# First-chunk residual rotation accumulated in PSUM, with statistics taken there, finer waits on the normalised tiles, and rearranged PE keep-warm matmuls

A Trainium2 kernel in raw Bass, reviewed for correctness before it was run.

## The reference

~~~python
import numpy as np
import jax
import jax.numpy as jnp
def _softmax(x, axis=-1):
    return jax.nn.softmax(x, axis=axis)
def _gelu(x):
    return jax.nn.gelu(x, approximate=True)
def _silu(x):
    return jax.nn.silu(x)
def _sigmoid(x):
    return jax.nn.sigmoid(x)
def _layernorm(x, axis=-1, eps=1e-05):
    m = jnp.mean(x, axis=axis, keepdims=True)
    v = jnp.var(x, axis=axis, keepdims=True)
    return (x - m) / jnp.sqrt(v + eps)
def _scatter_add(tgt, idx, src, axis=0):
    return tgt.at[idx].add(src)
def _segment_sum(src, seg, n):
    return jax.ops.segment_sum(src, seg, n)
kernel_name = 'mk_cond_seq_d2_seqx_r4_29cc88'
def setup_inputs(seed: int=0):
    np.random.seed(seed)
    _w = jnp.asarray
    def _rec_inputs():
        import jax
        import jax.numpy as jnp
        _rk = jax.random.key(seed)
        x = -0.0003482 + 1 * jax.random.normal(jax.random.fold_in(_rk, 1), (2, 1024, 288), jnp.float32)
        _lenS = 1024 - jax.random.randint(jax.random.fold_in(_rk, 7), (2,), 0, max(1, 1024 // 4) + 1, jnp.int32)
        _lenS2 = 1024 - jax.random.randint(jax.random.fold_in(_rk, 8), (2,), 0, max(1, 1024 // 4) + 1, jnp.int32)
        cond_1152 = 0.00257642 + 1.0011 * jax.random.normal(jax.random.fold_in(_rk, 11), (2, 288), jnp.float32)
        return (x, cond_1152)
    x, cond_1152 = _rec_inputs()
    def _L0_cond_setup():
        import jax, jax.numpy as jnp
        import numpy as np
        from jax.scipy.linalg import expm
        N, D, COND_DIM = (288, 64, 288)
        B, T = (16, 256)
        def _rotation(cond, W, b):
            v = jax.nn.silu(cond) @ W.T + b
            iu, ju = jnp.triu_indices(D, k=1)
            A = jnp.zeros((cond.shape[0], D, D), dtype=v.dtype)
            A = A.at[:, iu, ju].set(v).at[:, ju, iu].set(-v)
            return expm(A)
        key = jax.random.key(seed)
        k1, k2, k3, k4, k5 = jax.random.split(key, 5)
        x = jax.random.normal(k1, (B, T, N), dtype=jnp.float32)
        cond = jax.random.normal(k2, (B, COND_DIM), dtype=jnp.float32)
        P = jax.random.normal(k3, (N, D), dtype=jnp.float32)
        n_skew = D * (D - 1) // 2
        bound = 1.0 / np.sqrt(COND_DIM)
        W = jax.random.uniform(k4, (n_skew, COND_DIM), minval=-bound, maxval=bound, dtype=jnp.float32)
        b = jax.random.uniform(k5, (n_skew,), minval=-bound, maxval=bound, dtype=jnp.float32)
        return {'x': x, 'cond': cond, 'P': P, 'W': W, 'b': b}
    _L0_cond_all = _L0_cond_setup()
    _L0_cond_in = {k: v for k, v in _L0_cond_all.items() if k in ('P', 'W', 'b')}
    del _L0_cond_all
    def _L1_cond_setup():
        import jax, jax.numpy as jnp
        import numpy as np
        N, T, D, H = (32, 256, 288, 16)
        DH = D // H
        MLP = int(D * 4.0)
        EPS = 1e-06
        def _layernorm(x):
            m = jnp.mean(x, axis=-1, keepdims=True)
            v = jnp.var(x, axis=-1, keepdims=True)
            return (x - m) * jax.lax.rsqrt(v + EPS)
        def _modulate(x, shift, scale):
            return x * (1.0 + scale[:, None, :]) + shift[:, None, :]
        def _attention(x, qkv_w, qkv_b, proj_w, proj_b):
            n, t, d = x.shape
            scale = DH ** (-0.5)
            qkv = x @ qkv_w + qkv_b
            qkv = qkv.reshape(n, t, 3, H, DH)
            q, k, v = (qkv[:, :, 0], qkv[:, :, 1], qkv[:, :, 2])
            attn = jnp.einsum('nthd,ntkd->nthk', q * scale, k)
            attn = jax.nn.softmax(attn, axis=-1)
            out = jnp.einsum('nthk,ntkd->nthd', attn, v)
            out = out.transpose(0, 2, 1, 3).reshape(n, t, d)
            return out @ proj_w + proj_b
        def _mlp(x, fc1_w, fc1_b, fc2_w, fc2_b):
            h = jax.nn.gelu(x @ fc1_w + fc1_b, approximate=False)
            return h @ fc2_w + fc2_b
        key = jax.random.key(seed)
        ks = jax.random.split(key, 14)
        s = 0.02
        return {'x': jax.random.normal(ks[0], (N, T, D), jnp.float32), 'c': jax.random.normal(ks[1], (N, D), jnp.float32), 'qkv_w': jax.random.normal(ks[2], (D, 3 * D), jnp.float32) * s, 'qkv_b': jax.random.normal(ks[3], (3 * D,), jnp.float32) * s, 'proj_w': jax.random.normal(ks[4], (D, D), jnp.float32) * s, 'proj_b': jax.random.normal(ks[5], (D,), jnp.float32) * s, 'fc1_w': jax.random.normal(ks[6], (D, MLP), jnp.float32) * s, 'fc1_b': jax.random.normal(ks[7], (MLP,), jnp.float32) * s, 'fc2_w': jax.random.normal(ks[8], (MLP, D), jnp.float32) * s, 'fc2_b': jax.random.normal(ks[9], (D,), jnp.float32) * s, 'ada_w': jax.random.normal(ks[10], (D, 6 * D), jnp.float32) * s, 'ada_b': jax.random.normal(ks[11], (6 * D,), jnp.float32) * s}
    _L1_cond_all = _L1_cond_setup()
    _L1_cond_in = {k: v for k, v in _L1_cond_all.items() if k in ('qkv_w', 'qkv_b', 'proj_w', 'proj_b', 'fc1_w', 'fc1_b', 'fc2_w', 'fc2_b', 'ada_w', 'ada_b')}
    del _L1_cond_all
    return {'x': x, 'cond_1152': cond_1152, 'L0_cond_P': _L0_cond_in['P'], 'L0_cond_W': _L0_cond_in['W'], 'L0_cond_b': _L0_cond_in['b'], 'L1_cond_qkv_w': _L1_cond_in['qkv_w'], 'L1_cond_qkv_b': _L1_cond_in['qkv_b'], 'L1_cond_proj_w': _L1_cond_in['proj_w'], 'L1_cond_proj_b': _L1_cond_in['proj_b'], 'L1_cond_fc1_w': _L1_cond_in['fc1_w'], 'L1_cond_fc1_b': _L1_cond_in['fc1_b'], 'L1_cond_fc2_w': _L1_cond_in['fc2_w'], 'L1_cond_fc2_b': _L1_cond_in['fc2_b'], 'L1_cond_ada_w': _L1_cond_in['ada_w'], 'L1_cond_ada_b': _L1_cond_in['ada_b']}
def reference(x, cond_1152, L0_cond_P, L0_cond_W, L0_cond_b, L1_cond_qkv_w, L1_cond_qkv_b, L1_cond_proj_w, L1_cond_proj_b, L1_cond_fc1_w, L1_cond_fc1_b, L1_cond_fc2_w, L1_cond_fc2_b, L1_cond_ada_w, L1_cond_ada_b):
    import jax
    import jax.numpy as jnp
    def _L0_cond_ref(x, cond, P, W, b):
        import jax, jax.numpy as jnp
        import numpy as np
        from jax.scipy.linalg import expm
        N, D, COND_DIM = (288, 64, 288)
        B, T = (16, 256)
        def _rotation(cond, W, b):
            v = jax.nn.silu(cond) @ W.T + b
            iu, ju = jnp.triu_indices(D, k=1)
            A = jnp.zeros((cond.shape[0], D, D), dtype=v.dtype)
            A = A.at[:, iu, ju].set(v).at[:, ju, iu].set(-v)
            return expm(A)
        U, _ = jnp.linalg.qr(P)
        R = _rotation(cond, W, b)
        z = jnp.einsum('btn,nd->btd', x, U)
        z_rot = jnp.einsum('btd,bde->bte', z, R)
        x_rot = x + jnp.einsum('btd,nd->btn', z_rot - z, U)
        return x_rot
    def _L1_cond_ref(x, c, qkv_w, qkv_b, proj_w, proj_b, fc1_w, fc1_b, fc2_w, fc2_b, ada_w, ada_b):
        import jax, jax.numpy as jnp
        import numpy as np
        N, T, D, H = (32, 256, 288, 16)
        DH = D // H
        MLP = int(D * 4.0)
        EPS = 1e-06
        def _layernorm(x):
            m = jnp.mean(x, axis=-1, keepdims=True)
            v = jnp.var(x, axis=-1, keepdims=True)
            return (x - m) * jax.lax.rsqrt(v + EPS)
        def _modulate(x, shift, scale):
            return x * (1.0 + scale[:, None, :]) + shift[:, None, :]
        def _attention(x, qkv_w, qkv_b, proj_w, proj_b):
            n, t, d = x.shape
            scale = DH ** (-0.5)
            qkv = x @ qkv_w + qkv_b
            qkv = qkv.reshape(n, t, 3, H, DH)
            q, k, v = (qkv[:, :, 0], qkv[:, :, 1], qkv[:, :, 2])
            attn = jnp.einsum('nthd,ntkd->nthk', q * scale, k)
            attn = jax.nn.softmax(attn, axis=-1)
            out = jnp.einsum('nthk,ntkd->nthd', attn, v)
            out = out.transpose(0, 2, 1, 3).reshape(n, t, d)
            return out @ proj_w + proj_b
        def _mlp(x, fc1_w, fc1_b, fc2_w, fc2_b):
            h = jax.nn.gelu(x @ fc1_w + fc1_b, approximate=False)
            return h @ fc2_w + fc2_b
        ada = jax.nn.silu(c) @ ada_w + ada_b
        shift_msa, scale_msa, gate_msa, shift_mlp, scale_mlp, gate_mlp = jnp.split(ada, 6, axis=1)
        x = x + gate_msa[:, None, :] * _attention(_modulate(_layernorm(x), shift_msa, scale_msa), qkv_w, qkv_b, proj_w, proj_b)
        x = x + gate_mlp[:, None, :] * _mlp(_modulate(_layernorm(x), shift_mlp, scale_mlp), fc1_w, fc1_b, fc2_w, fc2_b)
        return x
    x = _L0_cond_ref(x, cond_1152, L0_cond_P, L0_cond_W, L0_cond_b)
    x = _L1_cond_ref(x, cond_1152, L1_cond_qkv_w, L1_cond_qkv_b, L1_cond_proj_w, L1_cond_proj_b, L1_cond_fc1_w, L1_cond_fc1_b, L1_cond_fc2_w, L1_cond_fc2_b, L1_cond_ada_w, L1_cond_ada_b)
    return x
_drawn_inputs = setup_inputs
def setup_inputs(seed=0):
    import zlib
    import numpy as np
    out = dict(_drawn_inputs(seed))
    spreads = {}
    factors = {'L1_cond_qkv_w': 8.0,
     'L1_cond_qkv_b': 8.0,
     'L1_cond_proj_w': 8.0,
     'L1_cond_proj_b': 22.1,
     'L1_cond_fc1_b': 64.0,
     'L1_cond_fc2_b': 23.03,
     'L1_cond_ada_b': 8.0,
     'L1_cond_fc1_w': 3.713,
     'L1_cond_fc2_w': 3.361}
    for name, (base, spread) in spreads.items():
        noise = np.random.default_rng([zlib.crc32(name.encode()), seed]).standard_normal(out[name].shape)
        drawn = base * np.exp(spread * noise) if base else spread * noise
        out[name] = jnp.asarray(drawn.astype(out[name].dtype))
    for name, factor in factors.items():
        out[name] = (out[name] * factor).astype(out[name].dtype)
    return out
~~~

## The kernel before

This version passed the check below.

Parts that the change does not touch are left out, as marked.

~~~python
from contextlib import ExitStack
import concourse.bass as bass
from concourse import mybir
F32 = mybir.dt.float32
F16 = mybir.dt.float16
ALU = mybir.AluOpType
ACT = mybir.ActivationFunctionType
AX = mybir.AxisListType
B, T, D = 2, 1024, 288
R = 64
H, DH = 16, 18
MLP = 4 * D
P = 128
NT = B * T // P
CH = 512
NCH = B * T // CH
TPC = CH // P
BLK = ((0, 128), (128, 128), (256, 32))
NF = MLP // P
NSKEW = R * (R - 1) // 2
WTILES = 16
WROWS = NSKEW // WTILES
SQUARINGS = 16
FINE = 64.0
EPS = 1e-6
def build(nc, x, c, pmat, wskew, bskew, qkv_w, qkv_b, proj_w, proj_b, fc1_w, fc1_b, fc2_w, fc2_b, ada_w, ada_b, out):
    with ExitStack() as ctx:
        def sb(name, shape, dt=F32):
            return ctx.enter_context(nc.sbuf_tensor(name, shape, dt))
        def sem(name):
            return ctx.enter_context(nc.semaphore(name))
        psum = ctx.enter_context(nc.psum_tensor("psum", [P, 8, 512], F32))
        bank = [psum[:, i, :] for i in range(8)]
        X = sb("X", [P, NT, D])
        big = sb("big", [P, 22528])
        WL = big[0:WROWS, 0:WTILES * D].rearrange("p (t n) -> p t n", t=WTILES)
        o = WTILES * D
        ZT = big[:, 0:T]
        ROT = big[:, T:T + D]
        AD = big[:, T + D:T + 3 * D].rearrange("p (g n) -> p g n", g=2)
        ADA = big[:, o:o + 18 * D].rearrange("p (b n) -> p b n", b=3)
        o += 18 * D
        SWP = big[:, o:o + 3 * D].rearrange("p (b n) -> p b n", b=3)
# ... lines 44 to 46 left out
        JUNK = big[0:WROWS, o:o + 4 * D].rearrange("p (a n) -> p a n", a=4)
# ... lines 48 to 50 left out
        XT = big[:, 22528 - 3 * B * T:22528].rearrange("p (b t) -> p b t", b=3)
        stage = sb("stage", [P, 18 * D])
        SWQ = stage[:, 0:9 * D].rearrange("p (b n) -> p b n", b=3)
        SW2 = stage[:, 9 * D:18 * D].rearrange("p (b n) -> p b n", b=NF)
        WQ = sb("WQ", [P, 5, 3 * D], F16)
        WP = sb("WP", [P, 5, D], F16)
# ... lines 57 to 59 left out
        GATE = sb("GATE", [P, 2, B, D])
        MOD = sb("MOD", [P, 4, 3, B])
# ... lines 62 to 77 left out
        VR = part(WROWS, 2, B, WTILES)
        BR = part(WROWS, WTILES)
        ADAB = part(1, 6 * D)
        below = part(P, R + 2)
        lowrow = sb("lowrow", [P, 1])
        TWO = part(R, R)
        II = part(P, P)
        PS = part(P, 3, R)
        PT2 = part(P, D)
        CT = part(P, 3, B)
        SC = part(P, 3, 3, B)
        GA = part(P, 2 * R + 2)
        RI = part(P, R + 2)
        SG = part(P, R)
        RHO = part(R, R)
        ROWS = part(P, 4, R + 1)
        CO = part(P, R + 2)
        DJ = part(R, R)
        dg = part(R, 8)
        V2 = part(P, R)
        UP = part(R, B, R)
        NEGI = part(P, R)
        XX = part(P, 2 * R)
        YY = part(P, 2, 2 * R)
# ... lines 102 to 105 left out
        GATEB = scratch[0:1, o:o + 2 * D].rearrange("p (g n) -> p g n", g=2)
        SC32 = scratch[:, o + 2 * D:o + 2 * D + 96].rearrange("p (b n) -> p b n", b=3)
        ST = sb("ST", [P, 2, 8, NT])
        MV = sb("MV", [P, 2, NT, 2])
        BN = sb("BN", [P, 2, 6])
        FOUR = sb("FOUR", [1, P], F16)
        SELV = sb("SELV", [P, DH], F16)
        ident16 = sb("ident16", [P, P], F16)
        MX = sb("MX", [P, NCH, 64])
        MRT = sb("MRT", [64, NCH, P], F16)
        RD = sb("RD", [P, 2, 2, 16])
        o = 0
        DX = D + 64
        XN = scratch[:, o:o + 2 * TPC * DX].rearrange("p (a t n) -> p a t n", a=2, t=TPC)
        o += 2 * TPC * DX
        T32 = scratch[:, o:o + 2 * CH].rearrange("p (a n) -> p a n", a=2)
        VG = scratch[:, 0:4 * CH].rearrange("p (a c g d) -> p a c g d", a=2, c=2, g=16)
        o += 2 * CH
        OT = [scratch[:, o + a_ * 5 * CH // 2:o + a_ * 5 * CH // 2 + CH] for a_ in range(2)]
        HT = scratch[:, o:o + 5 * CH].bitcast(F16).rearrange("p (a s n) -> p a s n", a=2, s=5)
        o += 5 * CH
        HV = scratch[:, o:o + 8 * D].bitcast(F16).rearrange("p (a h s d) -> p a h s d", a=8, h=H, s=2)
        assert o + 8 * D <= 4 * 2112 + 2 * D
        HQ = stage[:, 0:4096].bitcast(F16).rearrange("p (a w h c) -> p a w h c", a=TPC, w=2, h=H)
        TOK = scratch[:, 9312:9320]
        QKT = [big[:, 14336:22528].bitcast(F16).rearrange("p (w c) -> p w c", w=2),
               big[:, 0:8192].bitcast(F16).rearrange("p (w c) -> p w c", w=2)]
        VT = big[:, 8192:12288].bitcast(F16)
        E = big[:, 12288:12288 + 4 * CH].rearrange("p (a c n) -> p a c n", a=2, c=2)
        AO = stage[:, 0:NT * D].rearrange("p (b a e c d) -> p b a e c d", b=B, a=8, e=2, c=8)
        GT = [big[:, 0:NF * CH].bitcast(F16).rearrange("p (s f n) -> p s f n", s=2, f=NF),
              big[:, NF * CH:2 * NF * CH].bitcast(F16).rearrange("p (s f n) -> p s f n", s=2, f=NF)]
        G32 = big[:, 2 * NF * CH:2 * NF * CH + 2 * CH].rearrange("p (a n) -> p a n", a=2)
        YT = big[:, 2 * (NF + 1) * CH:2 * (NF + 1) * CH + 6 * D].rearrange("p (a n) -> p a n", a=6)
        vd = nc.dram_tensor("skew_entries", [B, NSKEW], F32, kind="Internal").ap()
# ... lines 141 to 166 left out
        xn_ready, tr_ready, t32_ready, cast_done, split_done = (
            sem(n) for n in ("xn_ready", "tr_ready", "t32_ready", "cast_done", "split_done"))
        qk_ready, qk_high, qk_low = sem("qk_ready"), sem("qk_high"), sem("qk_low")
        att_const = sem("att_const")
# ... lines 171 to 178 left out
        fc1_ready, gelu_sb, g_high, g_low = sem("fc1_ready"), sem("gelu_sb"), sem("g_high"), sem("g_low")
        fc2_ready, y_mul, y_ready = sem("fc2_ready"), sem("y_mul"), sem("y_ready")
        y_out = [sem(f"y_out{i}") for i in range(6)]
        xn_main = sem("xn_main")
        vg_clear, ot_ready, o_turned = sem("vg_clear"), sem("ot_ready"), sem("o_turned")
        PIV = [bank[0], bank[1]]
        SPREAD = [bank[2], bank[5]]
        FILL = [bank[3], bank[4]]
        EXPM = bank[6]
        MISC = bank[7]
        TWOP, BELOW, IIP, ROTP = MISC[R:P, 0:R], MISC[:, 2 * R:3 * R + 2], bank[2][:, 0:2 * R], bank[5]
        UPPER, LOWER = slice(0, R), slice(R, P)
        BRP = SPREAD[1][0:WROWS, D:D + WTILES]
        work = ["P'", (0, 0), (0, 1), (0, 2), (2, 0), (2, 1), (2, 2), (1, 0), (1, 1), (1, 2), (3, 0), (3, 1), (3, 2),
                "ada 0", (0, 3), (1, 3), "mod"]
        ADA_ROWS = ((0, 1, 3, 4), (2, 5))
        FG = len(work)
        work.append("ada 1")
        NFILL = FG + 5
        XDONE = [work.index((i + 2, 2)) + 1 for i in range(2)]
        pieces = []
        for n, w in enumerate(work[:FG]):
            pieces += [(n, p_) for p_ in range({"P'": 6, "mod": 3}.get(w, 4 if w[0] == "a" else 6 if w[1] == 3 else 4))]
        last_piece = {n: i for i, (n, _) in enumerate(pieces)}
        ROWS_AT = 4
        PRELUDE, KEEP = 2, 320
        LAG = 2
        EXP_AT = 44
        piece_at, k, room = [], 7, 2
        for n, _ in pieces:
            alone = work[n] == "ada 0" or work[n] in ((0, 3), (1, 3))
            if alone and room == 1:
                k += 1
            piece_at.append(k)
            room -= 1
            if alone or not room:
                k, room = k + 1, 2
        def skew_now(k):
            n = B * (k - 7) if k < 12 else 5 + k - 7
            return range(n, min(n + (2 if k < 12 else 1), B * WTILES)) if k >= 7 else range(0)
        V_END = 33
        NEXP = 3 + SQUARINGS
        LAST = max(piece_at[-1] + 3, EXP_AT + NEXP + 3, R + 1)
        assert sum(len(skew_now(k)) for k in range(V_END + 1)) == B * WTILES
        assert all(piece_at[last_piece[work.index((i, 3))]] >= V_END for i in range(2))
        TURN1_AT = 4
        TURN_AT = (2, 4, 6)
        def modulated(n):
            return n if n < NCH else n - NCH
        TRB = [bank[0], bank[1]]
        QB = [bank[2], bank[5], bank[6]]
        MXB, VB, PO = [bank[3], bank[4]], [bank[2], bank[7]], [bank[5], bank[6]]
        SB = [[bank[0], bank[1]], MXB]
        OB = VB
        FB = [bank[2], bank[3], bank[4]]
        YB = [bank[5], bank[6]]
        PARTS = ((0, 0, P), (1, 1, P), (2, 0, P), (3, 1, P), (0, 2, P), (1, 3, P), (4, 4, 98))
        TILES = (0, 2, 1, 3)
        NQ = 3 * TPC
        UB, CB = [bank[2], bank[5]], [bank[6], bank[7]]
        UNITS = 16 * B
        QSCALE = 8.0
        MROW = 16.0
        MASK = (240.0, -60000.0)
        HALVES = 3 * DH
        MROWS = HALVES + 8
# ... lines 245 to 253 left out
        JOB = {j: i for i, j in enumerate(jobs)}
        AHEAD = {24 + 3 * s_ // 2: s_ for s_ in range(16)}
        LATER = {st: 1 for st in range(16)}
        ROWS_LATER = {8: 2, 16: 3}
        PAIRED = 18
        DVE_AT = 17
        GATE_AT = 1
        NSLOT = 6 * 2 * NCH + 7 + 4
# ... lines 262 to 267 left out
        NORMS = [(0, TPC * n, TPC) for n in range(NCH)] + [(1, 8 * b, 8) for b in range(B)]
# ... lines 269 to 275 left out
        def _(sp):
# ... lines 277 to 279 left out
            for b, (r0, n) in enumerate(BLK):
                sp.dma_start(CT[0:n, b, :], c[:, r0:r0 + n].rearrange("b p -> p b"), allow_slow_non_contiguous=True).then_inc(in_c, 16)
            sp.dma_start(BR, bskew.rearrange("(p t) -> p t", p=WROWS)).then_inc(in_br, 16)
            sp.dma_start(WL, wskew.rearrange("(p t) n -> p t n", p=WROWS)).then_inc(in_w, 16)
# ... lines 284 to 305 left out
            for i in range(0, R - 1, 2):
                at, rows = i * (2 * R - 1 - i) // 2, min(2, R - 1 - i)
                src = bass.AP(tensor=vd.tensor, offset=vd.offset + at, ap=[[R - 2 - i, rows], [NSKEW, B], [1, R - 1 - i]])
                sp.dma_start(UP[i:i + rows, :, i + 1:R], src, allow_slow_non_contiguous=True).then_inc(up_in, 16)
            def max_row(n):
                if n < 2:
                    sp.wait_ge(col_done, JOB[("max", n)] + 1)
                else:
                    sp.wait_ge(mr_ready, n - 1)
# ... lines 315 to 326 left out
        def _(pool):
# ... lines 328 to 365 left out
            for src, dst, n, s_ in ((SWQ, WQ, 3 * D, in_wq), (SWP, WP, D, in_wp), (SW1, W1, MLP, in_w1)):
# ... lines 367 to 373 left out
                chain(pool.tensor_scalar(dst[r, 4, :], dst[r, 4, :], lowrow[r, :], None, ALU.mult))
                pool.tensor_tensor(dst[r, 4, :], src[r, 2, :], dst[r, 4, :], ALU.add).then_inc(weights, 1)
            pool.wait_ge(in_w2, 32)
            chain(pool.tensor_scalar(SW2, SW2, FINE, None, ALU.mult))
# ... lines 378 to 392 left out
            for t in range(NT):
                pool.wait_ge(proj_mul, t + 1)
                pool.tensor_tensor(X[:, t, :], X[:, t, :], YT[:, t % 6, :], ALU.add).then_inc(x_mid, 1)
        @block.tensor
        def _(pe):
            def clock(out, left, cols):
                pe.matmul(out[:, 0:cols], left, left[:, 0:1].broadcast_to([P, cols]), start=True, stop=True)
            pe.wait_ge(dense, 1)
# ... lines 401 to 407 left out
            pe.matmul(TWOP, ident[0:R, 0:R], TWO, start=True, stop=True)
            pe.matmul(BELOW, ident[:, :], below[:, :], start=True, stop=True).then_inc(two_ready, 1)
            clock(FILL[1], XX[:, :], KEEP)
            def filler(n, p_):
                f = FILL[n % 2]
                if p_ == 0 and n >= 2:
                    pe.wait_ge(fill_done, n - 1)
                if work[n] == "P'":
                    h, b = divmod(p_, 3)
                    r0, k = BLK[b]
                    mm = pe.matmul(f[R * h:R * h + R, r0:r0 + k], PS[0:k, b, :], ident[0:k, 0:k], start=True, stop=True)
                elif work[n] == "mod":
                    if p_ == 0:
                        pe.wait_ge(fill_done, work.index("ada 0") + 1)
                    r0, k = BLK[p_]
                    mm = pe.transpose(f[0:k, P * p_:P * p_ + P], AD[:, 0, r0:r0 + k], ident[:, :])
# ... lines 424 to 442 left out
                else:
                    i = work[n][0]
                    if p_ == 0:
                        pe.wait_ge(fill_done, XDONE[i])
                    q, b = divmod(p_, 3)
                    r0, k = BLK[b]
# ... lines 449 to 454 left out
            def gate(n):
                f = MISC
                pe.wait_ge(fill_done, n)
                g, b = divmod(n - FG - 1, 2)
                row = 32 * g + b
                pe.matmul(f[:, 0:D], ident[0:R, row:row + 1].broadcast_to([R, P]), AD[0:R, 1, :], start=True, stop=True).then_inc(fill_ready, 1)
            def skew_matrix():
                pe.wait_ge(consts, 2)
# ... lines 463 to 469 left out
            def exp_step(n):
# ... lines 471 to 474 left out
                for h in range(2):
                    cols = slice(R * h, R * h + R)
                    for b in range(B):
                        g = slice(R * b, R * b + R)
                        lhs = (XX if n < 3 else src)[g, R - R * h:2 * R - R * h]
                        mm = pe.matmul(EXPM[g, cols], lhs, src[g, cols], start=True, stop=True)
                mm.then_inc(exp_psum, 1)
            for k in range(LAST):
                j = k - LAG
                out = PIV[k % 2][LOWER, 0:R + 1]
                if 2 <= k <= R:
                    pe.wait_ge(row_ready, k - 1)
                if 0 <= j < R - 1:
                    pe.matmul(out, ident[LOWER, R + j:R + j + 1].broadcast_to([R, R]), ROWS[LOWER, j % 4, :], start=True, stop=False)
                if k < R:
                    pe.wait_ge(new, k + 2)
                    pe.matmul(PIV[k % 2][UPPER, 0:R + 1], ident[UPPER, k:k + 1].broadcast_to([R, R]), GA[UPPER, k:R + k + 1],
                              start=True, stop=True).then_inc(piv_row, 1)
                if 0 <= j < R - 1:
                    if k == LAG:
                        pe.wait_ge(consts, 2)
                    pe.wait_ge(new, k + 2)
                    pe.matmul(out, NEGI[LOWER, j:j + 1].broadcast_to([R, R]), GA[LOWER, k:R + k + 1], start=False, stop=False)
                    pe.wait_ge(a_sign, j + 1)
                    pe.matmul(out, SG[LOWER, j:j + 1].broadcast_to([R, R]), GA[LOWER, k:R + k + 1],
                              start=False, stop=True).then_inc(a_row, 1)
                if k < R:
                    clock(EXPM if k < EXP_AT else SPREAD[1], ident[:, :], KEEP)
                if 0 <= k - EXP_AT - 2 < NEXP:
                    exp_step(k - EXP_AT - 2)
                for i, (n, p_) in enumerate(pieces):
                    if piece_at[i] == k:
                        filler(n, p_)
                if k == ROWS_AT:
                    pe.wait_ge(silu, 1)
                for i in range(2 * (k - ROWS_AT), 2 * (k - ROWS_AT) + 2):
                    if 0 <= i < 6:
                        b, kb = divmod(i, 3)
                        r0, n = BLK[kb]
                        mm = pe.matmul(SPREAD[b][:, r0:r0 + n], SC32[0:n, kb, b:b + 1].broadcast_to([n, P]), ident[0:n, 0:n],
                                       start=True, stop=True)
                        if i == 5:
                            pe.wait_ge(in_br, 16)
                            mm = pe.matmul(BRP, ident[0:WROWS, 0:WROWS], BR, start=True, stop=True)
                        if kb == 2:
                            mm.then_inc(row_psum, 1)
                if k == EXP_AT:
                    skew_matrix()
            for p_ in range(3):
                filler(FG, p_)
            pe.wait_ge(basis, 2)
            pe.wait_ge(exp_sb, NEXP + 1)
            last = YY[:, NEXP % 2, :]
            for b in range(B):
                g = slice(R * b, R * b + R)
                mm = pe.matmul(EXPM[g, 0:R], last[g, R:2 * R], V2[g, :], start=True, stop=True)
            mm.then_inc(rot_psum, 1)
            filler(FG, 3)
            pe.wait_ge(rot_sb, 1)
            for b in range(B):
                g = slice(R * b, R * b + R)
                mm = pe.matmul(ROTP[g, 0:R], T1[g, :], V2[g, :], start=True, stop=True)
            mm.then_inc(rot_psum, 1)
            clock(SPREAD[0], ident[:, :], 3 * R)
            pe.wait_ge(rot_sb, 2)
            for b in range(B):
                g = slice(R * b, R * b + R)
                mm = pe.matmul(PIV[0][g, 0:D], NTs[g, :], PT2[g, :], start=True, stop=True)
            mm.then_inc(rot_psum, 1)
            clock(SPREAD[0], ident[:, :], KEEP)
            pe.wait_ge(rot_sb, 3)
            pe.wait_ge(fill_done, FG)
            def delta(t):
                if t == FG % 2:
                    pe.wait_ge(fill_done, FG + 1)
                if t >= 2:
                    pe.wait_ge(x_rot, t - 1)
                b, a = divmod(t, 8)
                g = slice(R * b, R * b + R)
                pe.matmul(FILL[t % 2][:, 0:D], ZT[g, P * a:P * a + P], ROT[g, :], start=True, stop=True).then_inc(delta_ready, 1)
            def turn(n, blocks=(0, 1, 2)):
                attended = NCH <= n < 2 * NCH
                if attended:
                    pe.wait_ge(o_norm, 8 * ((n - NCH) // 2 + 1))
                else:
                    pe.wait_ge(xn_ready, modulated(n) + 1)
                for b in blocks:
                    r0, k = BLK[b]
                    idx = 3 * n + b
                    if idx >= 2:
                        pe.wait_ge(split_done if NCH <= (idx - 2) // 3 < 2 * NCH else cast_done, idx - 1)
                    f = TRB[idx % 2]
                    for j in range(TPC):
                        cols = slice(P * j, P * j + P)
                        rows = 96 if b == 2 else P
                        if n < NCH:
                            mm = pe.matmul(f[0:rows, cols], XN[:, n % 2, j, r0:r0 + rows], order[:, :], start=True, stop=True)
                            continue
                        if not attended:
                            mm = pe.transpose(f[0:rows, cols], XN[:, n % 2, j, r0:r0 + rows], ident[:, :])
                            continue
                        at = D * (TPC * (n - NCH) + j) + r0
                        if b < 2:
                            mm = pe.transpose(f[:, cols], stage[:, at:at + P], ident[:, :])
                        else:
                            for g in range(3):
                                mm = pe.matmul(f[32 * g:32 * g + 32, cols], stage[:, at:at + 32], ident[:, :], start=True, stop=True)
                    mm.then_inc(tr_ready, 1)
            def maxima(s_):
                if s_ % 4 == 0:
                    pe.wait_ge(col_done, JOB[(s_ // 4, 1, 3)] + 1)
                if s_ == 0:
                    pe.wait_ge(x_rot, NT)
                else:
                    pe.wait_ge(mx_used, s_)
# ... lines 590 to 607 left out
            def job(i):
                if i == 0:
                    pe.wait_ge(att_const, 1)
                    pe.wait_ge(fill_done, NFILL)
                if i >= 2:
                    pe.wait_ge(col_done, i - 1)
# ... lines 614 to 621 left out
                else:
                    for hh in range(4):
                        for c_ in range(2):
                            mm = pe.matmul(out[R * c_:R * c_ + R, P * hh:P * hh + P], HQ[:, 2 * (pr % 2) + c_, w, 4 * q + hh, :],
                                           ident16[:, :], start=True, stop=True)
                mm.then_inc(col_ready, 1)
            def qkv(gu):
                n, i, a, w = unit(gu)
                if gu % NQ == 0:
                    pe.wait_ge(split_done, 3 * n + 3)
                    if n == 0:
                        pe.wait_ge(weights, 2)
                        pe.wait_ge(ht_ones, 2)
                if gu >= 2:
                    pe.wait_ge(qk_low, gu - 1)
                for p_, (a_, w_, r) in enumerate(PARTS):
                    mm = pe.matmul(UB[gu % 2][:, 0:D], HT[0:r, n % 2, a_, P * a:P * a + P], WQ[0:r, w_, D * w:D * w + D],
                                   start=(p_ == 0), stop=(p_ == 6))
                mm.then_inc(qk_ready, 1)
            for t in range(TPC + 2):
                delta(t)
                clock(SPREAD[0], ident[:, :], 2 * P)
            for _ in range(6):
                clock(SPREAD[0], ident[:, :], 2 * P)
            turn(0)
            for t in range(TPC + 2, 2 * TPC):
                delta(t)
            for gu in range(NSLOT):
                n, m = divmod(gu, NQ)
                if n < NCH:
                    if m in TURN_AT and n + 1 < NCH:
                        turn(n + 1, (TURN_AT.index(m),))
                    qkv(gu)
                for i in slots.get(gu, ()):
                    job(i)
                if gu in AHEAD:
                    maxima(AHEAD[gu])
                if m % 2 and m < 2 * TPC and n + 2 < NCH:
                    delta(TPC * (n + 2) + m // 2)
                if GATE_AT <= gu < GATE_AT + 4:
                    gate(FG + 1 + gu - GATE_AT)
            def scores(s_):
                if s_ % 8 == 0:
# ... lines 665 to 793 left out
        def _(act):
            act.wait_ge(in_c, 48)
            act.activation(SC[:, 0], CT[:, :, :], ACT.Exp, scale=-1.0).then_inc(silu_e, 1)
            def fill_out(n):
# ... lines 798 to 817 left out
                else:
# ... lines 819 to 822 left out
                    else:
                        act.wait_ge(v_all, 1)
                        cp = act.copy(ZT[:, CH * i:CH * i + CH], f[:, :])
                cp.then_inc(fill_done, 1)
            for k in range(LAST + 1):
                if k < R - 1:
# ... lines 829 to 831 left out
                    act.wait_ge(new, k + 3)
                    act.activation(ROWS[LOWER, k % 4, :], PIV[k % 2][UPPER, 0:R + 1], ACT.Copy, scale=RHO[:, k:k + 1]).then_inc(row_ready, 1)
                for n, i in last_piece.items():
                    if piece_at[i] == k - 1:
                        fill_out(n)
                if k == EXP_AT:
                    act.wait_ge(skew_psum, 1)
                    for h in range(2):
                        act.mul(XX[:, R * h:R * h + R], EXPM[:, 0:R], (1 - 2 * h) * 2.0 ** -SQUARINGS).then_inc(skew_ready, 1)
            act.wait_ge(diag, 1)
            act.activation(dg[:, 2:3], dg[:, 0:1], ACT.Sqrt, scale=1.0).then_inc(root, 1)
# ... lines 843 to 889 left out
            def job_out(i):
                act.wait_ge(col_ready, i + 1)
                src = CB[i % 2]
                if jobs[i][0] == "max":
                    act.mul(MRT[:, jobs[i][1], :], src[0:64, 0:P], 1.0 / MROW).then_inc(col_done, 1)
                    return
                pr, w, q = jobs[i]
                if pr == NCH:
                    act.wait_ge(x_rot, NT)
                if w == 2:
                    act.copy(columns(VT, 16 * pr, q)[0:R + 2 * DH], src[0:R + 2 * DH, :].rearrange("p (h v m) -> p h v m", h=4, v=16)).then_inc(col_done, 1)
                else:
                    act.copy(columns(QKT[pr // 4][:, w, :], 16 * (pr % 4), q), src.rearrange("p (h v m) -> p h v m", h=4, v=16)).then_inc(col_done, 1)
            norm_root(0)
            turn_out(0, 0)
            norm_root(1)
            for gu in range(NSLOT):
                n, m = divmod(gu, NQ)
                if n < NCH:
                    if m in TURN_AT and n + 1 < NCH:
                        turn_out(n + 1, 0, (TURN_AT.index(m),))
                    high(gu)
                for i in slots.get(gu, ()):
                    job_out(i)
                if GATE_AT <= gu < GATE_AT + 4:
                    fill_out(FG + 1 + gu - GATE_AT)
                if m == NQ - 1 and n + 2 < NCH:
                    norm_root(n + 2)
            def exponentials(s_):
                act.wait_ge(s_ready, s_ + 1)
                if s_ >= 2:
                    act.wait_ge(pv_ready, s_ - 1)
                act.activation(E[:, s_ % 2, :, :], psum[:, 3:5, :] if s_ > PAIRED and s_ % 2 else psum[:, 0:2, :], ACT.Exp, scale=DH ** -0.5 / (QSCALE * QSCALE)).then_inc(exp_done, 1)
            def v_out(w):
                act.wait_ge(vg_psum, w + 1)
# ... lines 925 to 931 left out
            def values_out(w):
# ... lines 933 to 935 left out
                for c_ in range(2):
                    act.copy(OT[c_], PO[c_]).then_inc(ot_ready, 1)
            def v_late_out(w, q):
                act.wait_ge(vcol_ready, 4 * (w - 4) + q + 1)
# ... lines 940 to 975 left out
        def _(dve):
# ... lines 977 to 980 left out
            dve.wait_ge(gram, 1)
            dve.tensor_copy(GA[UPPER, 0:R], EXPM[0:R, 0:R]).then_inc(new, 1)
            def silu_cond():
                dve.wait_ge(silu_e, 1)
                dve.tensor_scalar(SC[:, 1], SC[:, 0], 1.0, None, ALU.add).then_inc(silu_e, 1)
                dve.wait_ge(silu_e, 2)
                dve.reciprocal(SC[:, 2], SC[:, 1]).then_inc(silu_e, 1)
# ... lines 988 to 1020 left out
            for k in range(LAST):
                j = k - LAG
                if k <= R:
# ... lines 1024 to 1026 left out
                    if k >= LAG:
                        dve.wait_ge(a_row, j + 1)
                    dve.reciprocal(RI[at, k:k + 1], PIV[k % 2][at, 0:1]).then_inc(piv_inv, 1)
                    dve.wait_ge(piv_inv, k + 1)
                    dve.scalar_tensor_tensor(out=CO[at, k:k + 1], in0=GA[at, k:k + 1], scalar=RI[at, k:k + 1], in1=BELOW[at, k:k + 1],
                                             op0=ALU.mult, op1=ALU.mult).then_inc(coef, 1)
                    dve.wait_ge(coef, k + 1)
                    dve.scalar_tensor_tensor(out=GA[at, k + 1:R + k + 1], in0=PIV[k % 2][at, 1:R + 1], scalar=CO[at, k:k + 1],
                                             in1=GA[at, k + 1:R + k + 1], op0=ALU.mult, op1=ALU.add).then_inc(new, 1)
                    dve.wait_ge(new, k + 3)
                    if j >= 0:
# ... lines 1038 to 1041 left out
                if k == V_END:
                    dve.wait_ge(v_sum, B * WTILES)
                    dve.tensor_tensor(VR[:, 1], VR[:, 0], BRP.unsqueeze(1).broadcast_to([WROWS, B, WTILES]), ALU.add).then_inc(v_all, 1)
                if -1 <= k - EXP_AT - 2 < NEXP:
                    exp_out(k - EXP_AT - 2)
                if k == R - 1:
                    dve.wait_ge(piv_inv, R)
                    dve.tensor_tensor_reduce(DJ, RI[UPPER, 0:R], ident[0:R, 0:R], 0.25, 0.0, ALU.mult, ALU.add, dg[:, 0:1]).then_inc(diag, 1)
            dve.wait_ge(root, 1)
            dve.reciprocal(dg[:, 3:4], dg[:, 2:3]).then_inc(root, 1)
            dve.wait_ge(a_sign, R)
            dve.tensor_reduce(dg[:, 1:2], SG[LOWER, :], AX.X, ALU.add).then_inc(diag, 1)
            dve.wait_ge(root, 2)
            dve.tensor_scalar(dg[:, 4:5], dg[:, 3:4], dg[:, 0:1], dg[:, 2:3], ALU.mult, ALU.add).then_inc(root, 1)
            dve.wait_ge(root, 3)
            dve.wait_ge(diag, 2)
            dve.scalar_tensor_tensor(out=dg[:, 5:6], in0=dg[:, 1:2], scalar=1.0, in1=dg[:, 4:5], op0=ALU.subtract, op1=ALU.mult).then_inc(root, 1)
            dve.wait_ge(root, 4)
            dve.wait_ge(new, R + 2)
            dve.tensor_scalar(V2[UPPER, :], GA[UPPER, R:2 * R], dg[:, 5:6], None, ALU.mult).then_inc(basis, 1)
            dve.wait_ge(rot_psum, 1)
            dve.tensor_copy(T1[:, :], EXPM[:, 0:R]).then_inc(rot_sb, 1)
            dve.wait_ge(rot_psum, 2)
            dve.tensor_copy(NTs[:, :], ROTP[:, 0:R]).then_inc(rot_sb, 1)
            dve.wait_ge(rot_psum, 3)
            dve.tensor_copy(ROT[:, :], PIV[0][:, 0:D]).then_inc(rot_sb, 1)
            def stat(l, t):
                idx = NT * l + t
                if t >= 2 or l:
                    dve.wait_ge(bn_s, 2 * idx - 2)
                dve.bn_stats(BN[:, t % 2, :], X[:, t, :]).then_inc(bn_s, 1)
                dve.wait_ge(bn_s, 2 * idx + 1)
                dve.bn_aggr(MV[:, l, t, :], BN[:, t % 2, :]).then_inc(bn_s, 1)
            def norm_scales(q):
                l, t0, k = NORMS[q]
                s_ = ST[:, l, :, t0:t0 + k]
                dve.wait_ge(bn_s, 2 * (NT * l + t0 + k))
                dve.tensor_scalar(s_[:, 0, :], MV[:, l, t0:t0 + k, 1], EPS, None, ALU.add).then_inc(stats, 1)
                dve.wait_ge(root2, q + 1)
                dve.wait_ge(stats, q + 1)
                dve.reciprocal(s_[:, 2, :], s_[:, 1, :]).then_inc(scales, 1)
                dve.wait_ge(scales, 5 * q + 1)
                dve.tensor_tensor(s_[:, 3, :], s_[:, 2, :], s_[:, 2, :], ALU.mult).then_inc(scales, 1)
                dve.wait_ge(scales, 5 * q + 2)
                dve.tensor_tensor(s_[:, 4, :], s_[:, 3, :], s_[:, 0, :], ALU.mult).then_inc(scales, 1)
                dve.wait_ge(scales, 5 * q + 3)
                dve.tensor_scalar(s_[:, 5, :], s_[:, 4, :], -0.5, 1.5, ALU.mult, ALU.add).then_inc(scales, 1)
                dve.wait_ge(scales, 5 * q + 4)
                dve.tensor_tensor(s_[:, 6, :], s_[:, 5, :], s_[:, 2, :], ALU.mult).then_inc(scales, 1)
                dve.wait_ge(scales, 5 * q + 5)
            def source(n, l):
                if n >= 2:
                    dve.wait_ge(tr_ready, 3 * n - 3)
                for j in range(TPC):
                    t = TPC * (n % NCH) + j
                    dve.tensor_scalar(XN[:, n % 2, j, 0:D], X[:, t, :], MV[:, l, t, 0:1], ST[:, l, 6, t:t + 1],
                                      ALU.subtract, ALU.mult).then_inc(xn_main, 1)
                dve.wait_ge(xn_main, TPC * (modulated(n) + 1))
                dve.tensor_copy(XN[:, n % 2, :, D:DX].rearrange("p t (a c) -> p t a c", a=2),
                                XN[:, n % 2, :, D - 32:D].unsqueeze(2).broadcast_to([P, TPC, 2, 32])).then_inc(xn_ready, 1)
            def split(n, blocks=(0, 1, 2)):
                for b in blocks:
# ... lines 1104 to 1111 left out
                    else:
                        dve.wait_ge(t32_ready, 3 * modulated(n) + b + 1)
                        dve.tensor_tensor(low, T32[rows, idx % 2, :], high, ALU.subtract).then_inc(split_done, 1)
            def maximum(s_):
                dve.wait_ge(mx_ready, s_ + 1)
                n, u = divmod(s_, 8)
                dve.tensor_reduce(MX[:, n, :].rearrange("p (c g) -> p c g", c=2)[:, :, 4 * u:4 * u + 4],
                                  psum[:, 3:5, :].rearrange("p a (g c) -> p a g c", g=4), AX.X, ALU.max,
                                  negate=True).then_inc(mx_used, 1)
            def ones_rows(n):
                for a_ in range(2):
                    dve.memset(HT[96:P, a_, 4, :], FINE).then_inc(ht_ones, 1)
                dve.wait_ge(ht_ones, 2 * n + 2)
            def rotated(t):
                dve.wait_ge(delta_ready, t + 1)
                dve.tensor_tensor(X[:, t, :], FILL[t % 2][:, 0:D], X[:, t, :], ALU.add).then_inc(x_rot, 1)
                if t >= 1:
                    dve.wait_ge(x_rot, t)
                    if t % TPC:
                        stat(0, t - 1)
                if t % TPC == TPC - 1:
                    dve.wait_ge(x_rot, t + 1)
                    stat(0, t)
            for t in range(TPC):
                rotated(t)
            norm_scales(0)
            dve.wait_ge(fill_done, FG)
            source(0, 0)
            for t in range(TPC, TPC + 2):
                rotated(t)
            split(0)
            for t in range(TPC + 2, 2 * TPC):
                rotated(t)
            ones_rows(0)
            norm_scales(1)
            source(1, 0)
            def low(gu):
                n, i, a, w = unit(gu)
                dve.wait_ge(qk_high, gu + 1)
                src = UB[gu % 2][:, 0:D].rearrange("p (h d) -> p h d", h=H)
                if w == 2:
                    hi, lo = HV[:, 4 * (n % 2) + i, :, 0, :], HV[:, 4 * (n % 2) + i, :, 1, :]
                else:
                    hi = HQ[:, i, w, :, 0:DH]
                    lo = HQ[:, i, w, :, 2 * DH:3 * DH] if w else HQ[:, i, w, :, DH:2 * DH]
                dve.scalar_tensor_tensor(out=lo, in0=src, scalar=QSCALE / (FINE * FINE), in1=hi,
                                         op0=ALU.mult, op1=ALU.subtract).then_inc(qk_low, 1)
            for gu in range(NSLOT):
                n, m = divmod(gu, NQ)
                if n < NCH:
                    if m in TURN_AT and n + 1 < NCH:
                        split(n + 1, (TURN_AT.index(m),))
                    low(gu)
                if gu in AHEAD:
                    maximum(AHEAD[gu])
                if m % 2 and m < 2 * TPC and n + 2 < NCH:
                    rotated(TPC * (n + 2) + m // 2)
                if m == NQ - 1 and n + 2 < NCH:
# ... lines 1170 to 1235 left out
            def gelu_split(n):
                c_ = n - 2 * NCH
                for m in range(NF):
# ... lines 1239 to 1242 left out
                    if m == 0 and c_ >= 2:
                        dve.wait_ge(fc2_ready, TPC * (c_ - 1))
                    dve.tensor_scalar(GT[c_ % 2][:, 0, m, :], G32[:, idx % 2, :], FINE, None, ALU.mult).then_inc(g_high, 1)
                    dve.wait_ge(g_high, idx + 1)
                    dve.scalar_tensor_tensor(out=GT[c_ % 2][:, 1, m, :], in0=G32[:, idx % 2, :], scalar=FINE,
                                             in1=GT[c_ % 2][:, 0, m, :], op0=ALU.mult, op1=ALU.subtract).then_inc(g_low, 1)
            def result(n):
                for j in range(TPC):
# ... lines 1251 to 1255 left out
                    dve.wait_ge(y_mul, t + 1)
                    dve.tensor_tensor(YT[:, t % 6, :], YT[:, t % 6, :], X[:, t, :], ALU.add).then_inc(y_ready, 1)
            for n in range(2 * NCH, 3 * NCH):
                gelu_split(n)
# ... lines 1260 to 1264 left out
_INS = ["x", "cond_1152", "L0_cond_P", "L0_cond_W", "L0_cond_b", "L1_cond_qkv_w", "L1_cond_qkv_b", "L1_cond_proj_w",
        "L1_cond_proj_b", "L1_cond_fc1_w", "L1_cond_fc1_b", "L1_cond_fc2_w", "L1_cond_fc2_b", "L1_cond_ada_w", "L1_cond_ada_b"]
def kernel(**inputs):
# ... lines 1268 to 1273 left out
    for name in _INS:
        a = _np.ascontiguousarray(inputs[name])
        arrays[f"in_{name}_dram"] = a
        args.append(nc.dram_tensor(f"in_{name}_dram", a.shape, _mybir.dt.from_np(a.dtype), kind="ExternalInput").ap())
    args.append(nc.dram_tensor("out_0_dram", (2, 1024, 288), _mybir.dt.float32, kind="ExternalOutput").ap())
# ... lines 1279 to 1282 left out
~~~

## The change

For the first four token tiles, the PE preloads X into a PSUM bank through an identity matmul while it would otherwise run filler clocks, then accumulates the rotation delta on top. The rotated tile is therefore complete in PSUM: DVE takes its LayerNorm statistics straight from the bank while ACT copies it back to X, which shortens the path to the first normalisation. The transposes then start per tile on `xn_main` instead of waiting for the whole chunk. Keep-warm matmuls are dropped from steps that already carry enough work, and the later ones move to a free bank.

~~~diff
--- before.py
+++ after.py
@@ -187,8 +187,9 @@
         EXPM = bank[6]
         MISC = bank[7]
         TWOP, BELOW, IIP, ROTP = MISC[R:P, 0:R], MISC[:, 2 * R:3 * R + 2], bank[2][:, 0:2 * R], bank[5]
         UPPER, LOWER = slice(0, R), slice(R, P)
+        XB = [bank[2], bank[3], bank[7], bank[4]]
         BRP = SPREAD[1][0:WROWS, D:D + WTILES]
         work = ["P'", (0, 0), (0, 1), (0, 2), (2, 0), (2, 1), (2, 2), (1, 0), (1, 1), (1, 2), (3, 0), (3, 1), (3, 2),
                 "ada 0", (0, 3), (1, 3), "mod"]
         ADA_ROWS = ((0, 1, 3, 4), (2, 5))
@@ -203,14 +204,16 @@
         ROWS_AT = 4
         PRELUDE, KEEP = 2, 320
         LAG = 2
         EXP_AT = 44
-        piece_at, k, room = [], 7, 2
+        piece_at, k, room, full = [], 7, 2, set(range(ROWS_AT, ROWS_AT + 3))
         for n, _ in pieces:
             alone = work[n] == "ada 0" or work[n] in ((0, 3), (1, 3))
             if alone and room == 1:
                 k += 1
             piece_at.append(k)
+            if alone:
+                full.add(k)
             room -= 1
             if alone or not room:
                 k, room = k + 1, 2
         def skew_now(k):
@@ -497,12 +500,12 @@
                     pe.matmul(out, NEGI[LOWER, j:j + 1].broadcast_to([R, R]), GA[LOWER, k:R + k + 1], start=False, stop=False)
                     pe.wait_ge(a_sign, j + 1)
                     pe.matmul(out, SG[LOWER, j:j + 1].broadcast_to([R, R]), GA[LOWER, k:R + k + 1],
                               start=False, stop=True).then_inc(a_row, 1)
-                if k < R:
-                    clock(EXPM if k < EXP_AT else SPREAD[1], ident[:, :], KEEP)
                 if 0 <= k - EXP_AT - 2 < NEXP:
                     exp_step(k - EXP_AT - 2)
+                if k < R and k not in full:
+                    clock(EXPM if k < EXP_AT else SPREAD[1], ident[:, :], KEEP)
                 for i, (n, p_) in enumerate(pieces):
                     if piece_at[i] == k:
                         filler(n, p_)
                 if k == ROWS_AT:
@@ -519,8 +522,14 @@
                         if kb == 2:
                             mm.then_inc(row_psum, 1)
                 if k == EXP_AT:
                     skew_matrix()
+            def kept(t):
+                if t == 1:
+                    pe.wait_ge(fill_done, FG)
+                if t == 3:
+                    pe.wait_ge(fill_done, FG + 1)
+                pe.matmul(XB[t][:, 0:D], ident[:, :], X[:, t, :], start=True, stop=False)
             for p_ in range(3):
                 filler(FG, p_)
             pe.wait_ge(basis, 2)
             pe.wait_ge(exp_sb, NEXP + 1)
@@ -534,31 +543,29 @@
             for b in range(B):
                 g = slice(R * b, R * b + R)
                 mm = pe.matmul(ROTP[g, 0:R], T1[g, :], V2[g, :], start=True, stop=True)
             mm.then_inc(rot_psum, 1)
-            clock(SPREAD[0], ident[:, :], 3 * R)
+            kept(0)
             pe.wait_ge(rot_sb, 2)
             for b in range(B):
                 g = slice(R * b, R * b + R)
                 mm = pe.matmul(PIV[0][g, 0:D], NTs[g, :], PT2[g, :], start=True, stop=True)
             mm.then_inc(rot_psum, 1)
-            clock(SPREAD[0], ident[:, :], KEEP)
+            kept(1)
             pe.wait_ge(rot_sb, 3)
-            pe.wait_ge(fill_done, FG)
             def delta(t):
-                if t == FG % 2:
-                    pe.wait_ge(fill_done, FG + 1)
-                if t >= 2:
-                    pe.wait_ge(x_rot, t - 1)
+                if t == TPC:
+                    pe.wait_ge(bn_s, 2 * TPC)
+                if t >= TPC:
+                    pe.wait_ge(x_rot, max(t - 1, TPC))
                 b, a = divmod(t, 8)
                 g = slice(R * b, R * b + R)
-                pe.matmul(FILL[t % 2][:, 0:D], ZT[g, P * a:P * a + P], ROT[g, :], start=True, stop=True).then_inc(delta_ready, 1)
+                out = XB[t] if t < TPC else FILL[t % 2]
+                pe.matmul(out[:, 0:D], ZT[g, P * a:P * a + P], ROT[g, :], start=t >= TPC, stop=True).then_inc(delta_ready, 1)
             def turn(n, blocks=(0, 1, 2)):
                 attended = NCH <= n < 2 * NCH
                 if attended:
                     pe.wait_ge(o_norm, 8 * ((n - NCH) // 2 + 1))
-                else:
-                    pe.wait_ge(xn_ready, modulated(n) + 1)
                 for b in blocks:
                     r0, k = BLK[b]
                     idx = 3 * n + b
                     if idx >= 2:
@@ -566,8 +573,12 @@
                     f = TRB[idx % 2]
                     for j in range(TPC):
                         cols = slice(P * j, P * j + P)
                         rows = 96 if b == 2 else P
+                        if b == 0 and not attended:
+                            pe.wait_ge(xn_main, TPC * modulated(n) + j + 1)
+                        if b == 2 and not attended:
+                            pe.wait_ge(xn_ready, modulated(n) + 1)
                         if n < NCH:
                             mm = pe.matmul(f[0:rows, cols], XN[:, n % 2, j, r0:r0 + rows], order[:, :], start=True, stop=True)
                             continue
                         if not attended:
@@ -637,13 +648,17 @@
                 for p_, (a_, w_, r) in enumerate(PARTS):
                     mm = pe.matmul(UB[gu % 2][:, 0:D], HT[0:r, n % 2, a_, P * a:P * a + P], WQ[0:r, w_, D * w:D * w + D],
                                    start=(p_ == 0), stop=(p_ == 6))
                 mm.then_inc(qk_ready, 1)
-            for t in range(TPC + 2):
+            for t in range(TPC):
+                if t >= 2:
+                    kept(t)
                 delta(t)
-                clock(SPREAD[0], ident[:, :], 2 * P)
-            for _ in range(6):
-                clock(SPREAD[0], ident[:, :], 2 * P)
+            for _ in range(3):
+                clock(PIV[1], ident[:, :], 2 * P)
+            for t in range(TPC, TPC + 2):
+                delta(t)
+                clock(PIV[1], ident[:, :], 2 * P)
             turn(0)
             for t in range(TPC + 2, 2 * TPC):
                 delta(t)
             for gu in range(NSLOT):
@@ -899,8 +914,11 @@
                 if w == 2:
                     act.copy(columns(VT, 16 * pr, q)[0:R + 2 * DH], src[0:R + 2 * DH, :].rearrange("p (h v m) -> p h v m", h=4, v=16)).then_inc(col_done, 1)
                 else:
                     act.copy(columns(QKT[pr // 4][:, w, :], 16 * (pr % 4), q), src.rearrange("p (h v m) -> p h v m", h=4, v=16)).then_inc(col_done, 1)
+            for t in range(TPC):
+                act.wait_ge(delta_ready, t + 1)
+                act.copy(X[:, t, :], XB[t][:, 0:D]).then_inc(x_rot, 1)
             norm_root(0)
             turn_out(0, 0)
             norm_root(1)
             for gu in range(NSLOT):
@@ -1064,13 +1082,13 @@
             dve.wait_ge(rot_psum, 2)
             dve.tensor_copy(NTs[:, :], ROTP[:, 0:R]).then_inc(rot_sb, 1)
             dve.wait_ge(rot_psum, 3)
             dve.tensor_copy(ROT[:, :], PIV[0][:, 0:D]).then_inc(rot_sb, 1)
-            def stat(l, t):
+            def stat(l, t, tile=None):
                 idx = NT * l + t
                 if t >= 2 or l:
                     dve.wait_ge(bn_s, 2 * idx - 2)
-                dve.bn_stats(BN[:, t % 2, :], X[:, t, :]).then_inc(bn_s, 1)
+                dve.bn_stats(BN[:, t % 2, :], X[:, t, :] if tile is None else tile).then_inc(bn_s, 1)
                 dve.wait_ge(bn_s, 2 * idx + 1)
                 dve.bn_aggr(MV[:, l, t, :], BN[:, t % 2, :]).then_inc(bn_s, 1)
             def norm_scales(q):
                 l, t0, k = NORMS[q]
@@ -1132,18 +1150,20 @@
                 if t % TPC == TPC - 1:
                     dve.wait_ge(x_rot, t + 1)
                     stat(0, t)
             for t in range(TPC):
-                rotated(t)
+                dve.wait_ge(delta_ready, t + 1)
+                stat(0, t, XB[t][:, 0:D])
             norm_scales(0)
             dve.wait_ge(fill_done, FG)
+            dve.wait_ge(x_rot, TPC)
             source(0, 0)
             for t in range(TPC, TPC + 2):
                 rotated(t)
+            ones_rows(0)
             split(0)
             for t in range(TPC + 2, 2 * TPC):
                 rotated(t)
-            ones_rows(0)
             norm_scales(1)
             source(1, 0)
             def low(gu):
                 n, i, a, w = unit(gu)
~~~

## The check

The check is the build for the chip, then a run in the instruction-level simulator with its race detector on. The run must end, and the outputs must be finite and agree with the reference within bounds. The ways it can end:

A. it passes
B. a data race: two accesses to the same memory (SBUF, PSUM or DRAM) that nothing orders, a PSUM bank conflict among them
C. a semaphore race: a wait that different increments can meet, or an increment or clear that is not ordered with a wait and can change what the wait sees
D. deadlock or hang: instructions wait on each other for ever, whether the build finds the cycle, the simulator stops, or the run times out
E. NaN or inf turns up in an output or on the way
F. wrong values: finite, but they differ from the reference by more than the check allows
G. a read of memory that was never written or still holds another tile's data, or an access out of bounds
H. the build refuses the kernel: no space, an operand or instruction that the hardware rules do not allow, or a check of the builder such as low-precision accumulation
I. the chip stops the program with an error

## The review, before the run

**Accumulation groups.** `kept(t)` opens with `start=True, stop=False`, and `delta(t)` closes with `start=t >= TPC, stop=True`. Another `start=True` in the same bank between them would clear the written-bits.
- `kept(0)` is in bank 2. Before `delta(0)` the PE writes only bank 0 (`PIV[0]`) and bank 3 (`kept(1)`).
- `kept(1)` is in bank 3. Only `delta(0)` in bank 2 follows before `delta(1)`.
- Tiles 2 and 3 issue the pair back to back.
- The old clocks on `SPREAD[0]`, which is bank 2, would have destroyed this. They now write `PIV[1]`, bank 1.

**Earlier users of the XB banks.**
- Bank 2 (IIP): the old code already ran a clock there at the same point, after `pe.wait_ge(exp_sb, NEXP + 1)`.
- Bank 3 is `FILL[0]`. FG = 17, so item 16 ("mod") used it last; `kept(1)` waits `fill_done` 17.
- Bank 4 is `FILL[1]`, last used by item 17 ("ada 1"); `kept(3)` waits 18.
- Bank 7 (BELOW, TWOP): DVE's step-R reads precede `rot_sb` 3, and the sign work precedes `basis`. PE waits for both before `kept(2)`.

**Later users.** `delta(4)` waits `bn_s` 8 (two increments for each of four tiles) and `x_rot` 4, so both readers of all four banks have finished. `delta(5)` follows in PE order. `delta(6)` waits `x_rot` 5, which is `rotated(4)`. Gates (bank 7) and qkv (bank 2) come later on PE. Bank 1 returns to `turn(0)` on the same engine.

**ZT.** The removed `fill_done, FG` wait is now inside `kept(1)`, which runs before `delta(0)`.

**x_rot has two incrementers.** ACT supplies 1 to 4. DVE supplies 5 onward, after its own `dve.wait_ge(x_rot, TPC)`. No wait below 4 remains, and the total is still 16, so increments and waits are ordered.

**X.** ACT overwrites X[t] after `delta_ready` t+1, later in PE order than `kept(t)`'s read. `source(0, 0)` reads X after `x_rot` 4. The Pool adds come much later, behind DVE.

**turn.** Block 0 waits `xn_main` at 4·modulated(n)+j+1, matching four increments per `source`. For n = 8 that is 17 to 20, after 16 from layer 0. Block 1 reads columns 128:256, covered by block 0's waits. Block 2 reaches the extension columns and waits `xn_ready`. The extension write at D:DX does not overlap blocks 0 and 1.

**Deadlock.** Deltas 0–3 need only ROT and `fill_done`. ACT then copies, DVE takes statistics, and `norm_root(0)` follows the copies. Deltas 4 and 5 are issued before `turn(0)`, and DVE consumes them before `split(0)`. The old `delta(1)` already needed `fill_done` 18, so ACT produces it before `norm_root(0)`.

**ones_rows moved up.** It writes partitions 96–127 of slot 4. The split rows for block 2 appear to stop short of 96. It still precedes qkv's `ht_ones` wait.

**Clocks.** They signal nothing, and the move past `exp_step` touches different banks.

**Numerics.** The identity product plus fp32 accumulation replaces a DVE add, which is a negligible change. `bn_stats` sees the fp32 values that ACT copies.

**Least trusted place.** ACT runs `act.copy(X[:, t, :], XB[t][:, 0:D])` and DVE runs `stat(0, t, XB[t][:, 0:D])`. Both are released by the same `delta_ready` t+1, and nothing orders them. From the Trainium skill's VectorE cycle table, each is roughly 400 ns, so they overlap. The Trainium skill's PSUM page says simultaneous ScalarE and VectorE reads of one bank and quadrant collide on silicon. The check is a simulator with a race detector, and neither access writes the bank, so an ordinary conflict rule needing a write stays quiet. If the detector counts two reads, this fails at once; making ACT wait on `bn_s` 2t+1 would close it. The earlier code orders ACT's PIV read behind DVE with `new, k + 3`, but that wait also covers PE writes and does not settle the question.

Chances: A 0.60, B 0.30, C 0.02, D 0.03, E 0.01, F 0.02, G 0.01, H 0.01, I 0.00.

Forecast: A

## The result

The version failed with a data race.

~~~text
PsumBankConflict: PSUM bank conflict (core 0): Activation READ(psum) and the earlier DVE READ(psum) both use PSUM bank 2, partitions 0-31, and nothing orders them: the earlier instruction is DVE instruction #361 and engine Activation is only synchronized with DVE instructions through #360. Two engines may not access one 2048-byte PSUM bank within the same 32-partition quadrant at the same time, reads included and whether or not their bytes overlap (here partitions 0-127 on DVE and 0-127 on Activation): the bank is one single-ported RAM per partition and the hardware does not arbitrate. On trn2 the NEFF runs to completion and NRT reports TRAINIUM_NC_ERROR_TYPE_PSUM_COLLISION (NRT_EXEC_COMPLETED_WITH_ERR, code 1004), a colliding read can return corrupted data and a colliding Activation or DVE write is mostly dropped; measured for every pairing of a PE write, an Activation read or write and a DVE read or write in one block, clean across quadrants and across banks. Order the two with a semaphore wait, or put them on different banks. (neuron-cc's scheduler fences such pairs, in a pass concourse does not run; Tile serializes the accesses to each PSUM bank.)
Prior Instruction I-6893 : DVE BNStats wait:S[delta_ready]>=1 out=[dt.float32@BN_set:[[12, 128], [1, 6]]] in=[dt.float32@psum_set+1024:[[4096, 128], [1, 288]]]  update:S[bn_s]++1
Current Instruction I-5437 : ACT TensorCopy wait:S[delta_ready]>=1 out=[dt.float32@X_set:[[4608, 128], [1, 288]]] in=[dt.float32@psum_set+1024:[[4096, 128], [1, 288]]]  update:S[x_rot]++1
~~~

## The repair

A later version passed the same check. Against the failing version:

~~~diff
--- before.py
+++ after.py
@@ -1077,23 +1077,23 @@
             dve.wait_ge(root, 4)
             dve.wait_ge(new, R + 2)
             dve.tensor_scalar(V2[UPPER, :], GA[UPPER, R:2 * R], dg[:, 5:6], None, ALU.mult).then_inc(basis, 1)
             dve.wait_ge(rot_psum, 1)
             dve.tensor_copy(T1[:, :], EXPM[:, 0:R]).then_inc(rot_sb, 1)
             dve.wait_ge(rot_psum, 2)
             dve.tensor_copy(NTs[:, :], ROTP[:, 0:R]).then_inc(rot_sb, 1)
             dve.wait_ge(rot_psum, 3)
             dve.tensor_copy(ROT[:, :], PIV[0][:, 0:D]).then_inc(rot_sb, 1)
-            def stat(l, t, tile=None):
+            def stat(l, t):
                 idx = NT * l + t
                 if t >= 2 or l:
                     dve.wait_ge(bn_s, 2 * idx - 2)
-                dve.bn_stats(BN[:, t % 2, :], X[:, t, :] if tile is None else tile).then_inc(bn_s, 1)
+                dve.bn_stats(BN[:, t % 2, :], X[:, t, :]).then_inc(bn_s, 1)
                 dve.wait_ge(bn_s, 2 * idx + 1)
                 dve.bn_aggr(MV[:, l, t, :], BN[:, t % 2, :]).then_inc(bn_s, 1)
             def norm_scales(q):
                 l, t0, k = NORMS[q]
                 s_ = ST[:, l, :, t0:t0 + k]
                 dve.wait_ge(bn_s, 2 * (NT * l + t0 + k))
                 dve.tensor_scalar(s_[:, 0, :], MV[:, l, t0:t0 + k, 1], EPS, None, ALU.add).then_inc(stats, 1)
                 dve.wait_ge(root2, q + 1)
                 dve.wait_ge(stats, q + 1)
@@ -1145,23 +1145,22 @@
                 dve.tensor_tensor(X[:, t, :], FILL[t % 2][:, 0:D], X[:, t, :], ALU.add).then_inc(x_rot, 1)
                 if t >= 1:
                     dve.wait_ge(x_rot, t)
                     if t % TPC:
                         stat(0, t - 1)
                 if t % TPC == TPC - 1:
                     dve.wait_ge(x_rot, t + 1)
                     stat(0, t)
             for t in range(TPC):
-                dve.wait_ge(delta_ready, t + 1)
-                stat(0, t, XB[t][:, 0:D])
+                dve.wait_ge(x_rot, t + 1)
+                stat(0, t)
             norm_scales(0)
             dve.wait_ge(fill_done, FG)
-            dve.wait_ge(x_rot, TPC)
             source(0, 0)
             for t in range(TPC, TPC + 2):
                 rotated(t)
             ones_rows(0)
             split(0)
             for t in range(TPC + 2, 2 * TPC):
                 rotated(t)
             norm_scales(1)
             source(1, 0)
~~~

## Which parts matter

Each of these was run through the same check:

- only the part of the repair at lines 1090 to 1090 (from `dve.bn_stats(BN[:, t % 2, :], X[:, t, :] if tile is None else tile).th`) of the failing version: failed with a data race ("RaceCondition: Single-core race (core 0) / WRITE(X) without proper synchronization with prior op READ(X) which is DVE instruction #361, but this WRITE is only synchronized with DVE instructions through #360. / Prior Instruction I-6893 : DVE BNStats wait:S[delta_ready]>=1 out=[dt.float32@BN_set:[[12, 128], [1, 6]]] in=[dt.float32@X_set:[[4608, 128], [1, 288]]]  update:S[bn_s]++1")
- only the part of the repair at lines 1154 to 1158 (from `dve.wait_ge(delta_ready, t + 1)`) of the failing version: passed the check

## Why

**The fault.** The change gives the first four rotated tiles two readers on two engines. ACT copies the bank back to X:

- `act.wait_ge(delta_ready, t + 1)`
- `act.copy(X[:, t, :], XB[t][:, 0:D]).then_inc(x_rot, 1)`

DVE takes statistics from the same bank:

- `dve.wait_ge(delta_ready, t + 1)`
- `stat(0, t, XB[t][:, 0:D])`

Both are released by the same increment of `delta_ready`, which the PE makes when `delta(t)` closes the accumulation. That orders each reader behind the PE. It does not order one reader against the other.

**How the message comes about.** Both instructions carry `wait:S[delta_ready]>=1`, so this is trip t = 0. Both read `psum_set+1024`. A bank holds 512 fp32 values, so offset 1024 is bank 2, which is `XB[0]`.

The DVE instruction is the `BNStats`, number 361. ACT is ordered only behind DVE instructions through 360. That fits the chain from DVE to ACT in the printed code: DVE increments `rot_sb`, the PE waits `rot_sb` 3 and then issues `delta(0)`, and ACT waits on `delta_ready`. The `BNStats` comes after that chain leaves DVE. The wait in front of ACT's copy, on `delta_ready` 1, does not depend on it.

Both instructions only read the bank. The checker's rule says "reads included and whether or not their bytes overlap". Trips 1 to 3 have the same shape in banks 3, 7 and 4, but the message printed names this pair alone.

**What the repair does.** In the second part, the loop becomes `dve.wait_ge(x_rot, t + 1)` followed by `stat(0, t)`. With no third argument, `tile` is None and `bn_stats` reads `X[:, t, :]` in SBUF. ACT becomes the only reader of these four tiles in PSUM. The new wait orders DVE's read of X behind ACT's write of it. Only ACT increments `x_rot` up to 4, so the count t + 1 means that tile t has been copied.

The runs of parts decide which lines matter:

- The second part alone passed.
- The first part alone, the `bn_stats` line, moved the read to X but left DVE waiting on `delta_ready`. It failed with "WRITE(X) without proper synchronization with prior op READ(X)". Moving the read away from PSUM without moving the wait only exchanges one race for another.

The `bn_stats` line and the removal of `tile=None` from the signature are therefore clean-up. The dropped `dve.wait_ge(x_rot, TPC)` is redundant, because the last loop trip already waits for `x_rot` 4.

This cures the fault: the shared bank access is gone and the new dependency has a real semaphore. The price is that statistics now start after the copy, so they no longer overlap it.

**Not settled.** Two other repairs keep the statistics in PSUM: DVE waiting on `x_rot` t + 1 while still reading `XB[t]`, or ACT waiting on `bn_s` 2t + 1 before its copy. Either should order the two reads; both are not run.

## On a chip

It would probably do harm: the Trainium skill's PSUM page reports that a ScalarE read and a VectorE read of one bank and quadrant at the same time raise `PSUM_COLLISION`, end the run with status 1004 and mostly return wrong data. Here both reads cover all 128 partitions of the bank and one semaphore increment releases both, so an overlap in time is likely. This version itself was not run on a chip.

## The review in hindsight

The review found the exact pair of instructions, said that "nothing orders them", and gave B 0.30, yet forecast A. The step that went wrong is "neither access writes the bank, so an ordinary conflict rule needing a write stays quiet."

That assumed the checker uses the ordinary rule for memory races, under which two reads are harmless. Two things available before any run spoke against it. The description of letter B lists "a PSUM bank conflict among them" as its own kind of race. The PSUM page that the review cites in the sentence before states the bank rule with reads against reads included, because the bank itself is the contended thing. A checker that follows that rule has no reason to require a write.

The review also set aside `act.wait_ge(new, k + 3)` as not settling the question. That caution was fair: lines near it are left out.

The rest held up. The passing version keeps the bank plan, the accumulation groups, the finer `turn` waits, the moved `ones_rows` and the clock changes as reviewed. The review's proposed fix, ACT waiting on `bn_s` 2t + 1, is sound in its count, since `bn_stats` makes the odd increment; it is not run.

## What to carry to other kernels

When a change gives a PSUM bank a second reader on another engine, look for a semaphore between the two readers, not only between each reader and the PE. Two waits on the same producer count do not by themselves order the consumers, and on PSUM two unordered reads of one bank and quadrant from different engines already conflict. When moving a read from one buffer to another, move its wait too: here the read moved to X under the old wait raced with the copy that fills X.
